# A change to a kernel

A Trainium2 kernel in raw Bass. Each change is traced through the code before it is run; then its result is given, and at the end why.

## The kernel

This version passes the check below. Parts that the changes do not touch are left out, as marked.

~~~python
import numpy as np
import concourse.bass as bass
from concourse import mybir
from contextlib import ExitStack
F32 = mybir.dt.float32
F32R = mybir.dt.float32r
I32 = mybir.dt.int32
U32 = mybir.dt.uint32
ACT = mybir.ActivationFunctionType
ALU = mybir.AluOpType
AX = mybir.AxisListType
P = 128
D = 1024
KT = D // P
# ... lines 15 to 51 left out
class LayerNorm:
# ... lines 53 to 85 left out
    def g_sums(self, g, i, z_ok):
# ... lines 87 to 91 left out
        g.tensor_tensor(a, z[:, 0:2], z[:, 2:4], ALU.add).then_inc(self.halved, 1)
        if z_ok is not None:
            g.wait_ge(z_ok, i * KT + 8)
        g.tensor_tensor(b, z[:, 4:6], z[:, 6:8], ALU.add).then_inc(self.halved, 1)
        g.wait_ge(self.halved, 4 * i + 2)
        g.tensor_tensor(a, a, b, ALU.add).then_inc(self.summed, 1)
    def g_sqsums(self, g, i):
        sq = self.sq
        g.wait_ge(self.squared, self.PARTS * i + 1)
        g.tensor_tensor(sq[:, 0:2], sq[:, 0:2], sq[:, 2:4], ALU.add).then_inc(self.halved, 1)
        g.wait_ge(self.squared, self.PARTS * i + 2)
        g.tensor_tensor(sq[:, 4:6], sq[:, 4:6], sq[:, 6:8], ALU.add).then_inc(self.halved, 1)
        g.wait_ge(self.halved, 4 * i + 4)
        g.tensor_tensor(sq[:, 0:2], sq[:, 0:2], sq[:, 4:6], ALU.add).then_inc(self.sqsummed, 1)
# ... lines 106 to 117 left out
    def t_mean_tile(self, t, m, z_ok, before):
# ... lines 119 to 121 left out
        t.wait_ge(z_ok, before + m + 1)
# ... lines 123 to 169 left out
class DenseLN:
# ... lines 171 to 189 left out
    def due(self, n, at):
        i, m = divmod(n - at, KT)
# ... lines 192 to 284 left out
class L0Attn:
    def __init__(self, nc, K, w):
        self.nc, self.K, self.w = nc, K, w
    def project(self, s, o):
# ... lines 289 to 301 left out
        with nc.Block() as block:
# ... lines 303 to 318 left out
            def _(v):
                v.wait_ge(idx_in, 16)
                for b_ in range(BATCH):
                    v.tensor_scalar(idx2[:, :, b_], idx[:, :], float(BATCH), float(b_), ALU.mult, ALU.add).then_inc(idx2_ok, 1)
# ... lines 323 to 326 left out
                for i in range(CHUNKS):
                    for a_ in range(2):
                        n = 2 * i + a_
                        v.wait_ge(hi_ok, n + 1)
                        v.scalar_tensor_tensor(o.lo[:, a_, i * NT:(i + 1) * NT], acc[:, n % 4, :], b[:, a_:a_ + 1],
                                               o.hi[:, a_, i * NT:(i + 1) * NT].bitcast(F32), ALU.add, ALU.subtract).then_inc(lo_ok, 1)
# ... lines 333 to 366 left out
    def attend(self, s, o):
# ... lines 368 to 375 left out
        RING = 7
        PT = s.sb("PT", [P, RING, SEQ])
# ... lines 378 to 395 left out
        with nc.Block() as block:
# ... lines 397 to 418 left out
            def _(v):
# ... lines 420 to 424 left out
                for n, (b, g) in enumerate(steps):
# ... lines 426 to 429 left out
                    for h in range(G):
# ... lines 431 to 443 left out
                        for c in range(2):
                            v.wait_ge(mT, 2 * m + c + 1)
                            q = Q[:, h, c * NT:(c + 1) * NT]
                            v.tensor_tensor(q, q.bitcast(F32), st[:, c, :], ALU.add).then_inc(qm_ok, 1)
# ... lines 448 to 457 left out
            def _(a):
                a.wait_ge(selz_ok, 14)
                a.wait_ge(sel_ok, 2)
                for n, (b, g) in enumerate(steps):
# ... lines 462 to 466 left out
                    for kt in range(KTS):
                        for h in range(G):
                            m = (n * KTS + kt) * G + h
                            j = kt * G + h
                            if j >= RING:
                                a.wait_ge(pv, n * KTS + (j - RING) // G + 1)
                            a.wait_ge(s2, m + 1)
                            a.activation(PT[:, j % RING, :], S[:, m % 2, :], ACT.Exp).then_inc(exp_ok, 1)
# ... lines 475 to 477 left out
            def _(t):
                t.wait_ge(sel_ok, 2)
                for n, (b, g) in enumerate(steps):
# ... lines 481 to 516 left out
                    for kt in range(KTS + 1):
# ... lines 518 to 526 left out
                        if kt:
                            j = kt - 1
                            t.wait_ge(exp_ok, (n * KTS + j + 1) * G)
                            for c in range(2):
                                for h in range(G):
                                    last = t.matmul(O[HP * h:HP * h + HP, c * NT:(c + 1) * NT], o.v[:, b * KTS + j, g * G + h, :],
                                                    PT[:, (j * G + h) % RING, c * NT:(c + 1) * NT], start=j == 0, stop=j == KTS - 1)
# ... lines 534 to 538 left out
class L0Out(ThinLN):
# ... lines 540 to 579 left out
    def v_tile(self, v, i, m, acc, z, x):
        return v.scalar_tensor_tensor(z, acc, self.rows[:, m, GROUPS * P:], x, ALU.add, ALU.add)
# ... lines 582 to 608 left out
class L0Ffn(DenseLN):
# ... lines 610 to 631 left out
    def t_up(self, t, n):
        i, m = divmod(n, KT)
# ... lines 634 to 655 left out
    def v_tile(self, v, i, m, acc, z, x):
        return v.tensor_tensor(z, acc, x, ALU.add)
    def scalar(self, a):
        for n in range(CHUNKS * KT):
            i, m = divmod(n, KT)
# ... lines 661 to 671 left out
def unpermute(nc, K, w, scratch):
    with Stage(nc, "unperm") as s:
# ... lines 674 to 678 left out
        with nc.Block() as block:
            @block.vector
            def _(v):
                v.wait_ge(idx_in, 16)
                for b in range(BATCH):
                    v.tensor_scalar(idx2[:, :, b], idx[:, :], float(BATCH), float(b), ALU.mult, ALU.add).then_inc(idx_ok, 1)
# ... lines 685 to 714 left out
def conv(nc, K, w, qkv):
    M = 3 * W3 // P
    HALF = SEQ // 2
    RING = 4
    UNITS = M * BATCH
    with Stage(nc, "l1conv") as s:
# ... lines 721 to 724 left out
        V = s.sb("V", [P, RING, SEQ + 2 * HALF])
# ... lines 726 to 736 left out
        with nc.Block() as block:
# ... lines 738 to 749 left out
            def _(t):
                for u in range(UNITS):
                    m, bt = divmod(u, BATCH)
# ... lines 753 to 756 left out
                    for k in range(KT):
                        n = u * KT + k
                        Vk = V[:, n % RING]
# ... lines 760 to 771 left out
            def _(a):
# ... lines 773 to 777 left out
                for u in range(UNITS):
                    m, bt = divmod(u, BATCH)
# ... lines 780 to 786 left out
            def _(v):
                def weights(m):
# ... lines 789 to 791 left out
                    v.tensor_tensor(ends[:, :, :], G[:, m % 2, 0], G[:, m % 2, 3], ALU.add).then_inc(summed, 1)
                    v.wait_ge(summed, m + 1)
                    v.wait_ge(halved, m + 1)
                    v.scalar_tensor_tensor(G[:, m % 2, 1], ends[:, :, :], 0.5, mid[:, :, :], ALU.mult, ALU.add)
                    v.scalar_tensor_tensor(G[:, m % 2, 2], ends[:, :, :], 0.5, mid[:, :, :], ALU.mult, ALU.subtract).then_inc(g_made, 1)
                def piece(u, k):
                    n = u * KT + k
                    bt = u % BATCH
                    Vk = V[:, n % RING]
                    row = K.X[:, k, bt, :]
                    now = row[:, PAD:PAD + SEQ].rearrange("p (j w) -> p w j", w=2)
                    if n >= RING:
                        v.wait_ge(v_used, n - RING + 1)
                    v.tensor_tensor(Vk[:, 0:SEQ], row[:, PAD - 1:PAD - 1 + SEQ], row[:, PAD + 1:PAD + 1 + SEQ], ALU.subtract).then_inc(diff_made, 1)
                    v.tensor_tensor(Vk[:, SEQ:SEQ + HALF], now[:, 0], now[:, 1], ALU.add)
                    v.tensor_tensor(Vk[:, SEQ + HALF:], now[:, 1], now[:, 0], ALU.subtract).then_inc(pair_made, 1)
                def outputs(u):
                    m, bt = divmod(u, BATCH)
# ... lines 810 to 813 left out
                    v.tensor_tensor(even[:, :], even[:, :], acc[:, u % 2, 2, :], ALU.add).then_inc(parted, 1)
                    v.tensor_tensor(y[:, 1], odd[:, :], acc[:, u % 2, 3, :], ALU.subtract)
                    v.wait_ge(parted, 2 * u + 2)
                    v.tensor_tensor(y[:, 0], even[:, :], acc[:, u % 2, 0, :], ALU.add).then_inc(acc_free, 1)
                for u in range(UNITS):
                    m, bt = divmod(u, BATCH)
# ... lines 820 to 828 left out
def block_attention(nc, K, w, qkv):
# ... lines 830 to 833 left out
    with Stage(nc, "l1att") as s:
# ... lines 835 to 861 left out
        with nc.Block() as block:
# ... lines 863 to 873 left out
            def _(t):
# ... lines 875 to 879 left out
                def scores(n):
                    u, st = divmod(n, STEPS)
                    blk, half = divmod(st, 2)
# ... lines 883 to 891 left out
                for u in range(UNITS):
# ... lines 893 to 910 left out
                    for st in range(STEPS):
                        n = u * STEPS + st
                        blk, half = divmod(st, 2)
# ... lines 914 to 937 left out
            def _(v):
                link = Chain(v, order).link
                v.wait_ge(mask_ok, 2)
                for n in range(UNITS * STEPS):
# ... lines 942 to 945 left out
                    v.scalar_tensor_tensor(x, sc[:, :, :], DH ** -0.5, mask[:, None, :].to_broadcast([P, HH, BLK]), ALU.mult, ALU.add).then_inc(masked, 1)
# ... lines 947 to 950 left out
                    link(v.tensor_reduce(row[:, 1, :], x, AX.X, ALU.add))
# ... lines 952 to 954 left out
            def _(a):
# ... lines 956 to 967 left out
                for u in range(UNITS):
# ... lines 969 to 977 left out
                    for st in range(STEPS):
                        n = u * STEPS + st
                        blk, half = divmod(st, 2)
# ... lines 981 to 993 left out
class L1Proj(ThinLN):
# ... lines 995 to 1011 left out
    def v_tile(self, v, i, m, acc, z, x):
        return v.scalar_tensor_tensor(z, acc, self.b[:, m:m + 1], x, ALU.add, ALU.add)
# ... lines 1014 to 1030 left out
class Router:
# ... lines 1032 to 1063 left out
    def v_shift(self, v, j, link):
# ... lines 1065 to 1069 left out
        if self.top:
            v_b = self.gate_b[:, None, :].to_broadcast([P, QT, E])
            link(v.tensor_tensor(self.rest[:, :, :], lg, v_b, ALU.add))
# ... lines 1073 to 1079 left out
    def v_probs(self, v, j, link):
        E = self.E
        v.wait_ge(self.exped, j + 1)
        link(v.tensor_reduce(self.row[:, 0, :], self.p[:, :, :], AX.X, ALU.add))
# ... lines 1084 to 1129 left out
class L1Ffn(DenseLN):
# ... lines 1131 to 1203 left out
    def v_tile(self, v, i, m, acc, z, x):
# ... lines 1205 to 1207 left out
        return v.scalar_tensor_tensor(z, z, self.b[:, m:m + 1], x, ALU.add, ALU.add)
# ... lines 1209 to 1233 left out
class L3Ffn(DenseLN):
# ... lines 1235 to 1320 left out
    def v_tile(self, v, i, m, acc, z, x):
        return v.scalar_tensor_tensor(z, acc, self.b[:, m:m + 1], x, ALU.add, ALU.add)
# ... lines 1323 to 1342 left out
CT = DIN // P
# ... lines 1344 to 1349 left out
def l2_inproj(nc, K, w, xc_dram, ssm_dram):
    with Stage(nc, "l2in") as s:
# ... lines 1352 to 1372 left out
        with nc.Block() as block:
# ... lines 1374 to 1398 left out
                g.wait_ge(meanw_ok, 2)
                g.memset(meanw[B_AT:B_AT + 32, B_AT:B_AT + NS], 1.0 / NS).then_inc(meanw_ok, 1)
                g.wait_ge(meanw_ok, 3)
                g.memset(meanw[C_AT:C_AT + 32, C_AT:C_AT + NS], 1.0 / NS).then_inc(meanw_ok, 1)
            @block.tensor
            def _(t):
                def project(ct):
                    t.wait_ge(silu_ok, ct + 1)
                    for i in range(CHUNKS):
                        b, h = divmod(i, SEQ // NT)
                        last = t.matmul(ssm[:, i, :], Wx[:, ct, :], xc[:, ct % 2, b, h * NT:(h + 1) * NT], start=ct == 0, stop=ct == CT - 1)
                    last.then_inc(projected, 1)
                t.wait_ge(small_in, 64)
                for ct in range(CT):
                    t.wait_ge(w_in[ct % 2], 16 * (ct // 2 + 1))
                    for i in range(CHUNKS):
                        n = ct * CHUNKS + i
                        if n >= 4:
                            t.wait_ge(xp_ok, n - 3)
                        x = cols(K.X, i)
                        for k in range(KT):
                            last = t.matmul(acc[:, n % 4, :], W[:, ct % 2, k, :], x[:, k, :], start=k == 0, stop=k == KT - 1)
                        last.then_inc(acc_ready, 1)
                    if ct:
                        project(ct - 1)
                project(CT - 1)
                t.wait_ge(meanw_ok, 4)
                t.wait_ge(xp_ok, CT * CHUNKS)
                for i in range(CHUNKS):
                    t.wait_ge(sq_ok, i + 1)
                    t.matmul(acc[:, i, :], meanw[:, :], sq[:, i, :], start=True, stop=True).then_inc(ms, 1)
            @block.scalar
            def _(a):
                a.wait_ge(small_in, 64)
                a.wait_ge(pad_ok, 2)
                def silu(ct):
                    a.wait_ge(conved, ct + 1)
                    if ct >= 2:
                        a.wait_ge(projected, ct - 1)
                        a.wait_ge(stored[ct % 2], 16 * (ct // 2))
                    a.activation(xc[:, ct % 2], cv[:, :, :], ACT.Silu).then_inc(silu_ok, 1)
                for ct in range(CT):
                    for i in range(CHUNKS):
                        n = ct * CHUNKS + i
                        b, h = divmod(i, SEQ // NT)
                        if i == 0 and ct >= 2:
                            a.wait_ge(conved, ct - 1)
                        a.wait_ge(acc_ready, n + 1)
                        at = TAP - 1 + h * NT
                        a.activation(xp[:, ct % 2, b, at:at + NT], acc[:, n % 4, :], ACT.Copy).then_inc(xp_ok, 1)
                    if ct:
                        silu(ct - 1)
                silu(CT - 1)
                a.wait_ge(projected, CT)
                for i in range(CHUNKS):
                    a.activation(sq[:, i, :], ssm[:, i, :], ACT.Square).then_inc(sq_ok, 1)
                for i in range(CHUNKS):
                    a.wait_ge(ms, i + 1)
                    a.activation(rs[:, i, :], acc[:, i, :], ACT.Sqrt, bias=K.eps6[:, :]).then_inc(std_ok, 1)
            @block.vector
            def _(v):
                link = Chain(v, order).link
                v.wait_ge(small_in, 64)
                for ct in range(CT):
                    v.wait_ge(xp_ok, (ct + 1) * CHUNKS)
                    if ct:
                        v.wait_ge(silu_ok, ct)
                    x = xp[:, ct % 2]
                    link(v.tensor_scalar(cv[:, :, :], x[:, :, 0:SEQ], cw[:, ct, 0:1], cb[:, ct:ct + 1], ALU.mult, ALU.add))
                    for j in range(1, TAP):
                        ins = v.scalar_tensor_tensor(cv[:, :, :], x[:, :, j:j + SEQ], cw[:, ct, j:j + 1], cv[:, :, :], ALU.mult, ALU.add)
                        if j < TAP - 1:
                            link(ins)
                    ins.then_inc(conved, 1)
                v.wait_ge(std_ok, CHUNKS)
                link(v.reciprocal(rs[:, :, :], rs[:, :, :]))
                v.scalar_tensor_tensor(sq[:, :, :], ssm[:, :, :], lnw[:, 0:1], rs[:, :, :], ALU.mult, ALU.mult).then_inc(ssm_ok, 1)
SGR = 2
NSG = NS // SGR
KINDS = "YWYWYWYY"
PIECE = 2
PIECES = CT // PIECE
class OutProj:
    def __init__(self, s, K, w, y_dram, y_out, acc):
        self.K, self.w, self.y_dram, self.y_out, self.acc = K, w, y_dram, y_out, acc
        self.RING = 3
        self.W = s.sb("oW", [P, self.RING, PIECE, P])
        self.y = s.sb("oy", [P, self.RING, PIECE, NT])
        self.landed = [s.sem(f"o_in{j}") for j in range(self.RING)]
        self.used = s.sem("o_used")
        self.ready = s.sem("o_ready")
        self.added = s.sem("o_added")
    def place(self, n):
        c, r = divmod(n, KT * PIECES)
        return c, *divmod(r, PIECES)
    def load(self, e, n):
        c, m, kp = self.place(n)
        j = n % self.RING
        if n >= self.RING:
            e.wait_ge(self.used, n - self.RING + 1)
        for par in range(2):
            e.wait_ge(self.y_out[par], 16 * (c * CT // 2 + kp + 1))
        ks = slice(kp * PIECE, (kp + 1) * PIECE)
        e.dma_start(self.W[:, j], self.w["out_w"][m][:, ks]).then_inc(self.landed[j], 16)
        e.dma_start(self.y[:, j], self.y_dram[ks, :, c * NT:(c + 1) * NT].rearrange("k p t -> p k t")).then_inc(self.landed[j], 16)
    def matmuls(self, t, n):
        c, m, kp = self.place(n)
        j = n % self.RING
        t.wait_ge(self.landed[j], 32 * (n // self.RING + 1))
        tile = c * KT + m
        if kp == 0 and tile:
            t.wait_ge(self.added, tile)
# ... lines 1511 to 1516 stand in the diff
        x = cols(self.K.X, c)[:, m, :]
        v.tensor_tensor(x, self.acc, x, ALU.add).then_inc(self.added, 1)
def l2_scan(nc, K, w, xc_dram, ssm_dram, y_dram):
    SLOTS = 6
    BANKS = 5
    LEAD = 3
    with Stage(nc, "l2scan") as s:
        Bb = s.sb("Bb", [P, NS, NT])
        Cb = s.sb("Cb", [P, NS, NT])
        Wz = s.sb("Wz", [P, 2, KT, P])
        Wdt = s.sb("Wdt", [P, 2, P])
        A = s.sb("A", [P, CT, NS])
        dtb = s.sb("dtb", [P, CT])
        Dp = s.sb("Dp", [P, CT])
        carry = s.sb("carry", [P, CT, NS])
        ssm = s.sb("ssm", [P, 2, NT])
        xc = s.sb("xc", [P, 3, NT])
        dt = s.sb("dt", [P, 2, NT])
        dtx = s.sb("dtx", [P, NT])
        zs = s.sb("zs", [P, 2, NT])
        u = s.sb("u", [P, NT])
        l = s.sb("l", [P, NT])
        h = s.sb("h", [P, SLOTS, SGR, NT])
        ring = s.ps("ring", [P, BANKS, NT])
        yp = s.ps("yp", [P, NT])
        low_z = s.ps("low_z", [P, NT])
        oacc = s.ps("oacc", [P, NT])
        small_in = s.sem("small_in")
        a_ok = s.sem("a_ok")
        wz_in = [s.sem(f"wz_in{j}") for j in range(2)]
        wdt_in = [s.sem(f"wdt_in{j}") for j in range(2)]
        xc_in = [s.sem(f"xc_in{j}") for j in range(3)]
        ssm_in = [s.sem(f"ssm_in{j}") for j in range(2)]
        c_in = [s.sem(f"c_in{g}") for g in range(NSG)]
        b_in = [s.sem(f"b_in{g}") for g in range(NSG)]
        dt_ready, z_ready = s.sem("dt_ready"), s.sem("z_ready")
        absd, u_ok, l_ok, r_ok = (s.sem(x) for x in ("absd", "u_ok", "l_ok", "r_ok"))
        c_ok, lr_ok, dt_ok, dtx_ok, z_ok = (s.sem(x) for x in ("c_ok", "lr_ok", "dt_ok", "dtx_ok", "z_ok"))
        dA_ok, dBx_ok, h_ok, summed = (s.sem(x) for x in ("dA_ok", "dBx_ok", "h_ok", "summed"))
        hC_v, hC_g = s.sem("hC_v"), s.sem("hC_g")
        carried_v, carried_g = s.sem("carried_v"), s.sem("carried_g")
        y_ok = s.sem("y_ok")
        y_out = [s.sem(f"y_out{j}") for j in range(2)]
        order = s.sem("order")
        ITEMS = CHUNKS * CT
# ... lines 1562 to 1568 stand in the diff
            q, g = divmod(st + 1, NSG)
            return q * KINDS.count(k) + KINDS[:g].count(k)
        def carries(k, st):
            q, g = divmod(st + 1, NSG)
            whole = sum(first(i) for i in range(q))
            return whole * KINDS.count(k) + (KINDS[:g].count(k) if g and first(q) else 0)
        def wait_hC(e, st):
            if kind(st) == "Y":
                e.wait_ge(hC_v, upto("Y", st))
            else:
                e.wait_ge(hC_g, upto("W", st))
        def bank(st, j):
            return ring[:, (st * SGR + j) % BANKS, :]
        def wait_bank(e, st, j):
            n = st * SGR + j - BANKS
            if n >= 0:
                if kind(n // SGR) == "Y":
                    e.wait_ge(hC_v, upto("Y", n // SGR))
                else:
                    e.wait_ge(h_ok, n // SGR + 1)
        def runs(st):
            at = st * SGR % BANKS
            if at + SGR <= BANKS:
                return [(slice(0, SGR), ring[:, at:at + SGR, :])]
            return [(slice(j, j + 1), ring[:, (at + j) % BANKS:(at + j) % BANKS + 1, :]) for j in range(SGR)]
        with nc.Block() as block:
            @block.sync
            def _(e):
                def z_weights(q):
                    if q >= 2:
                        e.wait_ge(z_ready, q - 1)
                    e.dma_start(Wz[:, q % 2], w["in_z"][q % CT]).then_inc(wz_in[q % 2], 16)
                def dt_weights(q):
                    ct = q % CT
                    if q >= 2:
                        e.wait_ge(dt_ready, q - 1)
                    e.dma_start(Wdt[:, q % 2, :], w["dt_proj"][:, ct * P:(ct + 1) * P]).then_inc(wdt_in[q % 2], 16)
                def channels(q):
                    c, ct = divmod(q, CT)
                    e.dma_start(xc[:, q % 3, :], xc_dram[ct][:, c * NT:(c + 1) * NT]).then_inc(xc_in[q % 3], 16)
                def low_rank(c):
                    e.dma_start(ssm[:, c % 2, :], ssm_dram[:, c * NT:(c + 1) * NT]).then_inc(ssm_in[c % 2], 16)
                def rows(dst, at, c, sem):
                    src = ssm_dram[at:at + SGR, c * NT:(c + 1) * NT]
                    e.dma_start(dst, src[None, :, :].to_broadcast([P, SGR, NT])).then_inc(sem, 16)
                def rows_b(c, g):
                    if c:
                        e.wait_ge(dBx_ok, (c * CT - 1) * NSG + g + 1)
                    rows(Bb[:, g * SGR:(g + 1) * SGR, :], B_AT + g * SGR, c, b_in[g])
                def rows_c(c, g):
                    if c:
                        wait_hC(e, (c * CT - 1) * NSG + g)
                    rows(Cb[:, g * SGR:(g + 1) * SGR, :], C_AT + g * SGR, c, c_in[g])
                def store(q):
                    e.wait_ge(y_ok, q + 1)
                    c, ct = divmod(q, CT)
                    e.dma_start(y_dram[ct][:, c * NT:(c + 1) * NT], zs[:, q % 2, :]).then_inc(y_out[q % 2], 16)
                low_rank(0)
                for dst, name in ((A, "A_log"), (dtb, "dt_bias"), (Dp, "D")):
                    e.dma_start(dst[:], w[name]).then_inc(small_in, 16)
                dt_weights(0)
                channels(0)
                for g in range(2):
                    rows_b(0, g)
                    rows_c(0, g)
                dt_weights(1)
                channels(1)
                for g in range(2, NSG):
                    rows_b(0, g)
                    rows_c(0, g)
                z_weights(0)
                z_weights(1)
# ... lines 1641 to 1647 stand in the diff
                        channels(q + 2)
                    if ct == 1 and c and c + 1 < CHUNKS:
# ... lines 1650 to 1658 stand in the diff
                            if g >= 2:
                                rows_c(c + 1, g - 2)
                        for g in range(NSG - 2, NSG):
# ... lines 1662 to 1669 stand in the diff
            @block.tensor
            def _(t):
                def dt_tile(q):
                    c, ct = divmod(q, CT)
                    t.wait_ge(wdt_in[q % 2], 16 * (q // 2 + 1))
                    if ct == 0:
                        t.wait_ge(ssm_in[c % 2], 16 * (c // 2 + 1))
                    if q >= 2:
                        t.wait_ge(z_ok, q - 1)
                    elif q:
                        t.wait_ge(dt_ok, q)
                    t.matmul(low_z[:, :], Wdt[:, q % 2, :], ssm[:, c % 2, :], start=True, stop=True).then_inc(dt_ready, 1)
                def z_part(q, k0, k1):
                    if k0 == 0:
                        t.wait_ge(wz_in[q % 2], 16 * (q // 2 + 1))
                        t.wait_ge(dt_ok, min(q + 2, ITEMS))
                        if q == ITEMS - 1:
                            t.wait_ge(z_ok, q)
                    x = cols(K.X, q // CT)
                    for k in range(k0, k1):
                        last = t.matmul(low_z[:, :], Wz[:, q % 2, k, :], x[:, k, :], start=k == 0, stop=k == KT - 1)
                    if k1 == KT:
                        last.then_inc(z_ready, 1)
                def total(st):
                    q, g = divmod(st, NSG)
                    wait_hC(t, st)
                    if g == 0 and q:
                        t.wait_ge(y_ok, q)
                    for j in range(SGR):
                        last = t.matmul(yp[:, :], K.ident[:, :], h[:, st % SLOTS, j, :], start=g == 0 and j == 0, stop=g == NSG - 1 and j == SGR - 1)
                    last.then_inc(summed, 1)
                dt_tile(0)
                for st in range(STEPS):
                    q, g = divmod(st, NSG)
                    if g != 1 and st >= 2:
# ... lines 1705 to 1712 stand in the diff
                        z_part(q, 0, 3)
                    if g == 6:
                        z_part(q, 3, 6)
                    if g == 7:
                        z_part(q, 6, KT)
                total(STEPS - 2)
                total(STEPS - 1)
            @block.scalar
            def _(a):
                a.wait_ge(small_in, 48)
                a.activation(A[:, :, :], A[:, :, :], ACT.Exp).then_inc(a_ok, 1)
                def split(q):
                    ct = q % CT
                    a.wait_ge(dt_ready, q + 1)
                    if q:
                        a.wait_ge(c_ok, 2 * q)
                    if q >= 2:
                        a.wait_ge(dtx_ok, q - 1)
                    a.activation(u[:, :], low_z[:, :], ACT.Abs, bias=dtb[:, ct:ct + 1]).then_inc(absd, 1)
                    a.activation(dt[:, q % 2, :], low_z[:, :], ACT.Relu, bias=dtb[:, ct:ct + 1]).then_inc(r_ok, 1)
                def log1p(q):
                    a.wait_ge(absd, q + 1)
                    a.activation(u[:, :], u[:, :], ACT.Exp, scale=-1.0).then_inc(u_ok, 1)
                    a.wait_ge(u_ok, q + 1)
                    if q:
                        a.wait_ge(dt_ok, q)
                    a.activation(l[:, :], u[:, :], ACT.Ln, bias=K.one[:, :]).then_inc(l_ok, 1)
                def gate(q):
                    a.wait_ge(z_ready, q + 1)
                    if q >= 2:
                        a.wait_ge(y_out[q % 2], 16 * (q // 2))
                    a.activation(zs[:, q % 2, :], low_z[:, :], ACT.Silu).then_inc(z_ok, 1)
                split(0)
                log1p(0)
                a.wait_ge(a_ok, 2)
                for st in range(STEPS):
                    q, g = divmod(st, NSG)
                    c, ct = divmod(q, CT)
                    if g == 0:
                        a.wait_ge(dt_ok, q + 1)
                    for j in range(SGR):
                        n = g * SGR + j
                        wait_bank(a, st, j)
                        a.activation(bank(st, j), dt[:, q % 2, :], ACT.Exp, scale=A[:, ct, n:n + 1]).then_inc(dA_ok, 1)
                    if g == 1 and q:
                        gate(q - 1)
                    if g == 3 and q + 1 < ITEMS:
                        split(q + 1)
                    if g == 4 and q + 1 < ITEMS:
                        log1p(q + 1)
                gate(ITEMS - 1)
            @block.gpsimd
            def _(g_):
                def low(q):
                    g_.wait_ge(l_ok, q + 1)
                    g_.wait_ge(r_ok, q + 1)
                    g_.tensor_tensor(l[:, :], l[:, :], dt[:, q % 2, :], ALU.add).then_inc(lr_ok, 1)
                def dtx_(q):
                    g_.wait_ge(dt_ok, q + 1)
                    g_.wait_ge(xc_in[q % 3], 16 * (q // 3 + 1))
                    if q:
                        g_.wait_ge(dBx_ok, q * NSG)
                    g_.tensor_tensor(dtx[:, :], dt[:, q % 2, :], xc[:, q % 3, :], ALU.mult).then_inc(dtx_ok, 1)
                def make_dBx(st):
                    q, g = divmod(st, NSG)
                    if q % CT == 0:
                        g_.wait_ge(b_in[g], 16 * (q // CT + 1))
                    if g == 0:
                        g_.wait_ge(dtx_ok, q + 1)
                    if st >= SLOTS:
                        g_.wait_ge(summed, st - SLOTS + 1)
                    g_.tensor_tensor(h[:, st % SLOTS], dtx[:, None, :].to_broadcast([P, SGR, NT]), Bb[:, g * SGR:(g + 1) * SGR, :],
                                     ALU.mult).then_inc(dBx_ok, 1)
                low(0)
                dtx_(0)
                for st in range(LEAD):
                    make_dBx(st)
                for st in range(STEPS):
                    q, g = divmod(st, NSG)
                    c, ct = divmod(q, CT)
                    if q + 1 < ITEMS and g == 4:
                        low(q + 1)
                    if q + 1 < ITEMS and g == 5:
                        dtx_(q + 1)
                    if st + LEAD < STEPS:
                        make_dBx(st + LEAD)
                    if kind(st) == "Y":
                        continue
                    if ct == 0:
                        g_.wait_ge(c_in[g], 16 * (c + 1))
                    g_.wait_ge(h_ok, st + 1)
                    hs = h[:, st % SLOTS]
                    if first(q):
                        g_.tensor_copy(carry[:, ct, g * SGR:(g + 1) * SGR], hs[:, :, NT - 1]).then_inc(carried_g, 1)
                        g_.wait_ge(carried_g, carries("W", st))
                    g_.tensor_tensor(hs, hs, Cb[:, g * SGR:(g + 1) * SGR, :], ALU.mult).then_inc(hC_g, 1)
            @block.vector
            def _(v):
                link = Chain(v, order).link
                v.wait_ge(a_ok, 1)
                v.tensor_scalar(A[:, :, :], A[:, :, :], -1.0, None, ALU.mult).then_inc(a_ok, 1)
                def pre_c(q):
                    v.wait_ge(u_ok, q + 1)
                    v.wait_ge(r_ok, q + 1)
                    v.tensor_scalar(low_z[:, :], u[:, :], 1.0, -1.0, ALU.add, ALU.add).then_inc(c_ok, 1)
                    v.wait_ge(c_ok, 2 * q + 1)
                    v.tensor_tensor(low_z[:, :], u[:, :], low_z[:, :], ALU.subtract).then_inc(c_ok, 1)
                def pre_dt(q):
                    v.wait_ge(lr_ok, q + 1)
                    v.wait_ge(c_ok, 2 * q + 2)
                    v.tensor_tensor(dt[:, q % 2, :], l[:, :], low_z[:, :], ALU.add).then_inc(dt_ok, 1)
                def finish(q):
                    ct = q % CT
                    v.wait_ge(summed, (q + 1) * NSG)
                    link(v.scalar_tensor_tensor(yp[:, :], xc[:, q % 3, :], Dp[:, ct:ct + 1], yp[:, :], ALU.mult, ALU.add))
                    z = zs[:, q % 2, :]
                    v.wait_ge(z_ok, q + 1)
                    v.tensor_tensor(z, z, yp[:, :], ALU.mult).then_inc(y_ok, 1)
                pre_c(0)
                pre_dt(0)
                for st in range(STEPS):
                    q, g = divmod(st, NSG)
                    c, ct = divmod(q, CT)
                    hs = h[:, st % SLOTS]
                    v.wait_ge(dBx_ok, st + 1)
                    if not first(q):
                        if kind(st) == "Y":
                            v.wait_ge(carried_v, carries("Y", st - CT * NSG))
                        else:
                            v.wait_ge(carried_g, carries("W", st - CT * NSG))
                    for j in range(SGR):
                        n = g * SGR + j
                        init = 0.0 if first(q) else carry[:, ct, n:n + 1]
                        v.wait_ge(dA_ok, st * SGR + j + 1)
                        out = bank(st, j) if kind(st) == "Y" else hs[:, j, :]
                        last = v.tensor_tensor_scan(out, bank(st, j), hs[:, j, :], init, ALU.mult, ALU.add)
                    last.then_inc(h_ok, 1)
                    if kind(st) == "Y":
                        v.wait_ge(h_ok, st + 1)
                        if first(q):
                            for js, src in runs(st):
                                last = v.tensor_copy(carry[:, ct, g * SGR + js.start:g * SGR + js.stop], src[:, :, NT - 1])
                            last.then_inc(carried_v, 1)
                        if ct == 0:
                            v.wait_ge(c_in[g], 16 * (c + 1))
                        for js, src in runs(st):
                            last = v.tensor_tensor(hs[:, js], src, Cb[:, g * SGR + js.start:g * SGR + js.stop, :], ALU.mult)
                        last.then_inc(hC_v, 1)
                    if g == 1 and q:
                        finish(q - 1)
                    if g == 3 and q + 1 < ITEMS:
# ... lines 1864 to 1871 stand in the diff
    LAST = CHUNKS - 1
    TILE_SUMS_AT = {6: (0, 1, 2, 3, 4), 7: (5, 6)}
    def __init__(self, s, K, w, y_dram):
        super().__init__(s, K)
        self.w, self.y_dram = w, y_dram
        self.W = s.sb("W", [P, 3, CT, P])
        self.y = s.sb("y", [P, CT, NT])
        self.w_in = [s.sem(f"w_in{j}") for j in range(3)]
        self.y_in = s.sem("y_in")
    def sync(self, e):
        def load_w(m):
            e.dma_start(self.W[:, m % 3], self.w["out_w"][m]).then_inc(self.w_in[m % 3], 16)
        load_w(0)
        e.dma_start(self.y[:, :, :], self.y_dram[:, :, self.LAST * NT:].rearrange("k p t -> p k t")).then_inc(self.y_in, 16)
        load_w(1)
        load_w(2)
        for m in range(3, KT):
            e.wait_ge(self.acc_ready, m - 2)
            load_w(m)
    def tensor(self, t):
        t.wait_ge(self.y_in, 16)
        for m in range(KT):
            t.wait_ge(self.w_in[m % 3], 16 * (m // 3 + 1))
            if m >= self.ACC:
                t.wait_ge(self.acc_free, m - self.ACC + 1)
            for k in range(CT):
                last = t.matmul(self.acc[:, m % self.ACC, :], self.W[:, m % 3, k, :], self.y[:, k, :], start=k == 0, stop=k == CT - 1)
            last.then_inc(self.acc_ready, 1)
            if m < 2 * self.LAST:
                self.ln.t_var(t, m // 2) if m % 2 else self.ln.t_mean(t, m // 2)
            for k in self.TILE_SUMS_AT.get(m, ()):
                self.ln.t_mean_tile(t, k, self.acc_free, 0)
        self.ln.t_mean_tile(t, KT - 1, self.acc_free, 0)
        self.ln.t_var_last(t)
    def vector(self, v):
        link = Chain(v, self.v_order).link
        for m in range(KT):
            v.wait_ge(self.acc_ready, m + 1)
            x = self.ln.chunk(self.LAST)[:, m, :]
            v.tensor_tensor(x, self.acc[:, m % self.ACC, :], x, ALU.add).then_inc(self.acc_free, 1)
            if m < 2 * self.LAST:
                i = m // 2
                self.ln.v_scale(v, i, link, self.ln.chunk(i)) if m % 2 else self.ln.v_centre(v, i)
        self.ln.v_centre(v, self.LAST)
        self.ln.v_scale(v, self.LAST, link, self.ln.chunk(self.LAST))
    def scalar(self, a):
        for i in range(CHUNKS):
            self.ln.a_square(a, i)
            self.ln.a_std(a, i)
def l2_attn(nc, K, w):
    xc_dram = nc.dram_tensor("l2_xc", (CT, P, T), F32, kind="Internal").ap()
    ssm_dram = nc.dram_tensor("l2_ssm", (P, T), F32, kind="Internal").ap()
    y_dram = nc.dram_tensor("l2_y", (CT, P, T), F32, kind="Internal").ap()
    l2_inproj(nc, K, w, xc_dram, ssm_dram)
    l2_scan(nc, K, w, xc_dram, ssm_dram, y_dram)
    with Stage(nc, "l2out") as s:
        L2Out(s, K, w, y_dram).run(nc)
def host_l2attn(i):
    wi = i['L2_attn_in_proj_w']
    xpw = np.zeros((DIN, P), np.float32)
    x = i['L2_attn_x_proj_w'].T
    xpw[:, :R] = x[:, :R]; xpw[:, B_AT:B_AT + NS] = x[:, R:R + NS]; xpw[:, C_AT:C_AT + NS] = x[:, R + NS:]
    lnw = np.zeros((P, 1), np.float32)
    lnw[:R, 0] = i['L2_attn_dt_ln_w']; lnw[B_AT:B_AT + NS, 0] = i['L2_attn_B_ln_w']; lnw[C_AT:C_AT + NS, 0] = i['L2_attn_C_ln_w']
    dtp = np.zeros((P, DIN), np.float32)
    dtp[:R] = i['L2_attn_dt_proj_w'].T
    tile = lambda a: a.reshape(KT, P, CT, P).transpose(2, 1, 0, 3)
    chan = lambda a: a.reshape(CT, P, -1).transpose(1, 0, 2)
    return dict(in_x=tile(wi[:, :DIN]), in_z=tile(wi[:, DIN:]), conv_w=chan(i['L2_attn_conv_w']), conv_b=chan(i['L2_attn_conv_b'])[..., 0],
        ln_w=lnw, x_proj=chan(xpw), dt_proj=dtp, A_log=chan(i['L2_attn_A_log']), dt_bias=chan(i['L2_attn_dt_bias'])[..., 0],
        D=chan(i['L2_attn_D_param'])[..., 0], out_w=i['L2_attn_out_proj_w'].T.reshape(CT, P, KT, P).transpose(2, 1, 0, 3))
GS = 128
def unpack_l2_weights(nc, w_packed_T, w_scales_T, perm2, scratch):
    HT = D // 2 // P
    with Stage(nc, "unpack") as s:
        packed = s.sb("packed", [P, 2, D], I32)
        scale = s.sb("scale", [P, 2, D])
        nib = s.sb("nib", [P, 2, D], I32)
        w = s.sb("w", [P, 2, D])
        idx = s.sb("idx", [P, 2, HT], I32)
# ... lines 1952 to 1956 left out
        with nc.Block() as block:
# ... lines 1958 to 1969 left out
            def _(v):
                for t in range(HT):
                    v.wait_ge(loaded[t % 2], 48 * (t // 2 + 1))
                    for h in range(2):
# ... lines 1974 to 1981 left out
                        v.scalar_tensor_tensor(w[:, h, :], nib[:, h, :], -8.0, scale[:, t % 2, :], ALU.add, ALU.mult).then_inc(made, 1)
# ... lines 1983 to 1992 left out
class L2Ffn(DenseLN):
# ... lines 1994 to 2013 left out
    def v_tile(self, v, i, m, acc, z, x):
        return v.scalar_tensor_tensor(z, acc, self.b[:, m:m + 1], x, ALU.add, ALU.add)
# ... lines 2016 to 2075 left out
def l3_attend(nc, K, w, qk, vt, oT):
    with Stage(nc, "l3att") as s:
# ... lines 2078 to 2090 left out
        with nc.Block() as block:
# ... lines 2092 to 2124 left out
            def _(v):
                link = Chain(v, order).link
                v.wait_ge(bv_in, 16)
                for n in range(N):
# ... lines 2129 to 2137 left out
                    if n:
                        v.wait_ge(op_ready, n)
                        for m in range(DK):
                            last = v.tensor_scalar(oT[:, m, (n - 1) * P:n * P], op[:, m, 0:P], bv[:, m:m + 1], None, ALU.add)
                        last.then_inc(o_ok, 1)
                v.wait_ge(op_ready, N)
                for m in range(DK):
                    last = v.tensor_scalar(oT[:, m, (N - 1) * P:N * P], op[:, m, 0:P], bv[:, m:m + 1], None, ALU.add)
# ... lines 2146 to 2162 left out
class L3Out(ThinLN):
# ... lines 2164 to 2180 left out
    def v_tile(self, v, i, m, acc, z, x):
        return v.scalar_tensor_tensor(z, acc, self.b[:, m:m + 1], x, ALU.add, ALU.add)
# ... lines 2183 to 2247 left out
~~~

## The check

Each version is built for the chip and then run in the instruction-level simulator with its race detector on. The run must end, and the outputs must be finite and agree with the reference within bounds. A version can fail by a data race, a semaphore race, a deadlock, NaN or inf, wrong values, a read of memory that it has not written, or a refusal by the build. The simulator fills memory that was never written with NaN and refuses most reads of bytes that still belong to an earlier tile.

## Change 1, to the kernel above

~~~diff
--- before.py
+++ after.py
@@ -1511,6 +1511,9 @@
         for k in range(PIECE):
             last = t.matmul(self.acc, self.W[:, j, k], self.y[:, j, k], start=kp == 0 and k == 0, stop=kp == PIECES - 1 and k == PIECE - 1)
         last.then_inc(self.used, 1)
+    def before(self, q):
+        c, ct = divmod(q - CT, CT)
+        return c * KT * PIECES + max(ct - 1, 0) * KT * PIECES // (CT - 1)
     def add(self, v, tile):
         c, m = divmod(tile, KT)
         v.wait_ge(self.used, (tile + 1) * PIECES)
@@ -1562,7 +1565,6 @@
         STEPS = ITEMS * NSG
         HALVES = SEQ // NT
         proj = OutProj(s, K, w, y_dram, y_out, oacc[:, :])
-        PER = KT * PIECES // CT
         kind = lambda st: KINDS[st % NSG]
         first = lambda q: (q // CT) % HALVES == 0
         def upto(k, st):
@@ -1641,7 +1643,7 @@
                 low_rank(1)
                 for q in range(ITEMS):
                     c, ct = divmod(q, CT)
-                    n = (q - CT + 1) * PER
+                    ahead = range(proj.before(q + 1), proj.before(q + 2)) if CT <= q + 1 < ITEMS else ()
                     if q:
                         store(q - 1)
                     if q + 2 < ITEMS:
@@ -1650,9 +1652,8 @@
                         low_rank(c + 1)
                     if q + 2 < ITEMS:
                         dt_weights(q + 2)
-                    if q + 1 >= CT and q + 1 < ITEMS:
-                        for j in range(3):
-                            proj.load(e, n + j)
+                    for n in ahead[:proj.RING]:
+                        proj.load(e, n)
                     if ct == CT - 1 and c + 1 < CHUNKS:
                         for g in range(NSG):
                             rows_b(c + 1, g)
@@ -1662,8 +1663,8 @@
                             rows_c(c + 1, g)
                     if q + 2 < ITEMS:
                         z_weights(q + 2)
-                    if q + 1 >= CT and q + 1 < ITEMS:
-                        proj.load(e, n + 3)
+                    for n in ahead[proj.RING:]:
+                        proj.load(e, n)
                 store(ITEMS - 1)
                 for j in range(2):
                     e.wait_ge(y_out[j], 16 * ITEMS // 2)
@@ -1705,8 +1706,8 @@
                         total(st - 2)
                     if g == 0 and st:
                         total(st - 1)
-                    if q >= CT and g < PER:
-                        proj.matmuls(t, (q - CT) * PER + g)
+                    if q >= CT and proj.before(q) + g < proj.before(q + 1):
+                        proj.matmuls(t, proj.before(q) + g)
                     if g == 1 and q + 1 < ITEMS:
                         dt_tile(q + 1)
                     if g == 5:
@@ -1864,8 +1865,9 @@
                         pre_c(q + 1)
                     if g == 4 and q + 1 < ITEMS:
                         pre_dt(q + 1)
-                    if g == 5 and q >= CT and q % 2 == 1:
-                        proj.add(v, (q - CT) // 2)
+                    if g == 5 and q >= CT:
+                        for tile in range(proj.before(q) // PIECES, proj.before(q + 1) // PIECES):
+                            proj.add(v, tile)
                 finish(ITEMS - 1)
 class L2Out(DenseLN):
     NZ = 0
~~~

### Trace

1. The diff, hunk by hunk.
 - `OutProj.before(q)` is new: pieces assigned before item q.
 - `PER` is removed from `l2_scan`.
 - In sync, `n` becomes `ahead`, the pieces of item q+1.
 - The first group of loads is now `ahead[:proj.RING]` (slots of `W`/`y`, `landed`, `used`, `y_out`).
 - The second group is `ahead[proj.RING:]`, after `z_weights`.
 - Tensor calls `matmuls` at step g while `before(q) + g < before(q + 1)` (PSUM `oacc`, `used`, `added`).
 - Vector at g == 5 adds every tile completed in the item (`added`, `K.X`).

2. Constants. KINDS has 8 letters, so NSG = 8. KT = 8. `PER = KT * PIECES // CT` is 4 because PIECES = CT/2. The old code added one tile every two items and 8 tiles per chunk, so CT = 16, PIECES = 8 and there are 64 pieces per chunk. The definitions of CHUNKS and NT are left out; the loop arithmetic for the first projected chunk needs neither, provided CHUNKS exceeds 1, as the old schedule requires.

3. `before` by hand for c = 0 is `max(ct-1,0)*64//15`. Items 16 to 32 give 0, 0, 4, 8, 12, 17, 21, 25, 29, 34, 38, 42, 46, 51, 55, 59, 64. Item 16 has no piece, and items 20, 24, 28 and 31 have five. These sum to 64, and item 32 starts at 64, so ranges are contiguous. At most g = 4 is used, below 8. No piece is skipped or repeated.

4. Do the loads read y data not yet stored? Piece 0 is loaded in sync iteration 16, wanting stores 0 and 1. Piece 7 has kp = 7 and wants `y_out[1] >= 128`, that is store 15, issued in iteration 16. It is loaded in iteration 17. The wait in `load` covers each. `gate` waits for `y_out` before refilling zs, so stores of one parity are serialized and the DMA counts cannot mix. This closes.

5. Ring slots: load n waits `used >= n - 2`, which means piece n-3 finished reading slot n % 3. Each slot gets 32 per use and `matmuls` waits `32 * (n // 3 + 1)`. Larger groups do not alter that.

6. Can the fifth load stall sync fatally? For item 20, pieces are 12..16. Piece 16 is loaded at the end of iteration 19 and waits `used >= 14`, met after piece 13 at item 20, g = 1. Tensor reaches it without anything from sync iteration 20: `dt_weights(21)` was issued in iteration 19 ahead of these loads. It closes.

7. At a chunk change, iteration 31 has `ahead = range(64, 64)`, empty, so only rows are loaded. Iteration 32 loads 64..67 for item 33. Sound.

8. Next, where does a tile boundary fall inside an item? `matmuls` waits `added >= tile` when kp == 0. Vector adds only at g == 5. Boundaries:
 - piece 8: item 19, g = 0; tile 0 was added in item 18.
 - piece 16: item 20, g = 4; needs tile 1, added in item 20, g = 5.
 - piece 24: item 22, g = 3; piece 32: item 24, g = 3.
 - piece 40: item 26, g = 2; piece 48: item 28, g = 2.
 - piece 56: item 30, g = 1.
 So tensor blocks until vector gets to g = 5 of the same item, several times.

9. Item 26, piece 40 at g = 2, base B = 208. Before blocking, tensor has issued total(B-1) at g = 0, `dt_tile(27)` at g = 1 and total(B) at g = 2. Vector needs dBx of B+5, which asks `summed >= B`; this holds. Its `pre_dt(27)` needs `low(27)` at gpsimd g = 4, after make_dBx(B+6) at g = 3, which wants `summed >= B+1`; total(B) supplies it. Scalar's `split(27)` has `dt_ready` and then `log1p` follows. Vector reaches g = 5 and adds tile 4, releasing tensor. The g = 3 and g = 4 cases have even more totals issued, so they close too, merely with a stall.

10. Item 30, base 240. `before(30) = 832 // 15 = 55`, `before(31) = 59`. Piece 55 runs at g = 0 and completes tile 6. At g = 1 the piece is 56: `place(56)` is c 0, m 7, kp 0, tile 7, so `t.wait_ge(self.added, 7)`. Tile 6 is in `range(55 // 8, 59 // 8)` = {6}, so vector adds it at item 30, g == 5, after its g = 3 and g = 4 work. `added` is 6 until then.

11. Can vector get there? At g == 3 it calls `pre_c(31)`, whose first line is `v.wait_ge(u_ok, q + 1)`, here 32. `u_ok` 32 comes from scalar `log1p(31)` at g == 4, after `split(31)` at g == 3, which waits `dt_ready >= 32`. That increment is the matmul of `dt_tile(31)`.

12. Where is `dt_tile(31)`? In the tensor stream at item 30: `if g == 1 and q + 1 < ITEMS: dt_tile(q + 1)`, placed after `proj.matmuls(t, proj.before(q) + g)` in the same g = 1 step. Could it be fetched past the blocked wait? Each engine has one instruction stream, and the Trainium skill's PSUM page says MATMULs start and complete in program order, the reordering being of LDWEIGHTS only. The wait for `added` stands in front of it.

13. The circle: tensor waits for `added` 7 before `dt_tile(31)`; scalar waits for `dt_ready` 32; vector waits for `u_ok` 32 at g = 3; the add that raises `added` to 7 is at g = 5 behind that. No other engine increments `added`, `dt_ready` or `u_ok` in the printed code, and sync holds none of them. The old pieces, four per item, always began a tile at g = 0 of an even item, one item after its predecessor's add.

14. Data hazards on `oacc` and `K.X`: the first piece of a tile waits for `added`, and `add` waits for `used >= (tile + 1) * 8`. Chunk c's `z_part` reads precede its pieces in tensor order. No race appears before item 30.

15. Weighing: the cycle depends only on program order and counts, so it is met on every schedule, in item 30, before any output. The forecast is a deadlock among tensor, scalar and vector.

Verdict before the run: it deadlocks (chance of passing: 2 in 100).

### Result

The version deadlocked.

~~~text
DeadlockException: Deadlock detected!
simulate(): machine quiescent with 15 timeline(s) still parked — deadlock:
  Core 0: ACT waits for PE, PE waits for DVE, DVE waits for ACT.
  Core 0: ACT is stuck at I-16903 (EventSemaphore, just before kernel.py:1732): l2scan_dt_ready (Sem148) is 31 and must be >= 32. PE I-13789 (Matmult, kernel.py:1682) would add 1, but comes 3 instructions after I-13785, where PE is stuck; 32 more instructions would add to it.
  Core 0: PE is stuck at I-13785 (Matmult, kernel.py:1512): l2scan_o_added (Sem176) is 6 and must be >= 7. DVE I-22804 (TensorTensor, kernel.py:1521) would add 1, but comes 12 instructions after I-22782, where DVE is stuck; 17 more instructions would add to it.
  Core 0: DVE is stuck at I-22782 (EventSemaphore, just before kernel.py:1818): l2scan_u_ok (Sem151) is 31 and must be >= 32. ACT I-16911 (Activation, kernel.py:1736) would add 1, but comes 5 instructions after I-16903, where ACT is stuck; 32 more instructions would add to it.
  Core 0: SP is stuck at I-11509 (EventSemaphore, just before kernel.py:1502): l2scan_o_used (Sem174) is 56 and must be >= 57. PE I-13786 (Matmult, kernel.py:1512) would add 1, 
~~~

## Trying a fix

Steps 10 to 13 found it: PE holds at `added` 6 of 7 (piece 56, item 30), ACT at `dt_ready` 31 of 32, DVE at `u_ok` 31 of 32. SP's cut line follows. Piece 56 must come after both `dt_tile(31)` and `total(240)`; starting pieces at g = 1 supplies both.

~~~diff
--- before.py
+++ after.py
@@ -1707,6 +1707,6 @@
                     if g == 0 and st:
                         total(st - 1)
-                    if q >= CT and proj.before(q) + g < proj.before(q + 1):
-                        proj.matmuls(t, proj.before(q) + g)
+                    if g and q >= CT and proj.before(q) + g - 1 < proj.before(q + 1):
+                        proj.matmuls(t, proj.before(q) + g - 1)
                     if g == 1 and q + 1 < ITEMS:
                         dt_tile(q + 1)
~~~

Piece 56 moves to g = 2, behind `dt_tile(31)` and `total(240)`, so gpsimd gets `summed` 241 and reaches `low(31)`; vector then reaches its add. Other same-item boundaries fall at g = 3 to 5, and all five pieces still fit. The new risks also close by count: piece 63 at g = 5 needs no later vector work, and the fifth load waits only for the piece at g = 2. A hidden second fault remains possible. Chance of passing: 91 in 100.

The patched version passed the check.

The passing run confirms that starting the pieces at g = 1 clears the deadlock, and it shows no second fault; it was not run on a chip. The patch cures the fault and keeps `before` and its five-piece items. It gives up the g = 0 slot, so each piece comes one step later. "waits only for the piece at g = 2" is false as written: `load` also has `e.wait_ge(self.y_out[par], ...)`. For a fifth load that count has already been met, because an earlier load of the same chunk waited for at least as much. Another place to mend is `before`, by moving the tile starts.

## Why change 1 failed

A wait on an in-order engine holds everything behind it, so nothing behind it may be needed, directly or through another engine, before the engine that must answer has answered. The rule comes from the code and the message. Before the change, each tile opened at g = 0 of an even item, with its predecessor added in the item before. A chip would hang too: the waits are unsatisfiable whatever the timing, which the Trainium skill's debugging page lists as a cause of hangs.

The trace in hindsight. The forecast was right, and steps 10 to 13 decided it. Step 7 is false in "so only rows are loaded": sync iteration 31 also issues `channels(33)`, `dt_weights(33)` and `z_weights(33)`; only the projection loads are empty. This does not touch the verdict. The result shows that the earlier blocked tile starts, from item 20 to item 28, did clear, as steps 8 and 9 held. Step 2 derived CT = 16 from the old schedule, because `CT = DIN // P` is printed but the value of `DIN` is left out, and the counts in the message agree. The failing run ended before later chunks; the patched version ran through them with the race detector on and no race was reported, which agrees with step 14.

To carry over. When work pieces are redistributed over steps of an in-order engine, find each step where a piece first waits on another engine, and check that the engine that must answer needs nothing issued behind that wait, directly or through a third engine, before it answers.
